# A change to a kernel

A Trainium2 kernel in raw Bass. Each change is traced through the code before it is run; then its result is given, and at the end why.

## The inputs

From the reference program:

~~~python
kernel_name = 'mk_flamingo_gated_d1_seqx_r8_f2a926'
~~~

The reference program's inputs, by name, type and shape:

~~~text
x: float32 [8, 256, 128]
ctx_1024: float32 [8, 512, 128]
mask_BxSxS2_bf1: bool [8, 256, 512]
g_xattn: float32 [1]
g_ffn: float32 [1]
L0_xattn_Wq: float32 [128, 128]
L0_xattn_bq: float32 [128]
L0_xattn_Wk: float32 [128, 128]
L0_xattn_bk: float32 [128]
L0_xattn_Wv: float32 [128, 128]
L0_xattn_bv: float32 [128]
L0_xattn_Wo: float32 [128, 128]
L0_xattn_bo: float32 [128]
L0_ffn_router_w: float32 [128, 16]
L0_ffn_router_b: float32 [16]
L0_ffn_w1: float32 [16, 128, 256]
L0_ffn_b1: float32 [16, 256]
L0_ffn_w2: float32 [16, 256, 128]
L0_ffn_b2: float32 [16, 128]
~~~

## The kernel

This version passes the check below. Parts that the changes do not touch are left out, as marked.

~~~python
from contextlib import ExitStack
import numpy as np
import concourse.bass as bass
from concourse import mybir
F32 = mybir.dt.float32
F32R = mybir.dt.float32r
BF16 = mybir.dt.bfloat16
I32 = mybir.dt.int32
ALU = mybir.AluOpType
ACT = mybir.ActivationFunctionType
AX_X = mybir.AxisListType.X
B, NQ, NK, E = 8, 256, 512, 128
H, D = 16, 8
P = 128
QT, KT = NQ // P, NK // P
G, HG = 4, 4
R = 32
NEXP, TOPK, FF = 16, 4, 256
MT = FF // P
TOK = B * NQ
# ... lines 21 to 26 stand in the diff
EPS = 1e-5
MASKED = 1e30
LN_STEPS = 2 * QT + 2 + 9
GUESS = float(0x5F3759DF - 2 ** 30 - 2 ** 22)
def stack_selectors():
    sel = np.zeros((P, 4, G, P), np.float32)
    for g in range(G):
# ... lines 34 to 38 left out
    ones = np.zeros((P, 1), np.float32)
# ... lines 40 to 42 left out
def build(nc, t):
    ctx = ExitStack()
    with ctx:
        def sb(name, shape, dt=F32):
            return ctx.enter_context(nc.sbuf_tensor(name, shape, dt))
        def sem(name):
            return ctx.enter_context(nc.semaphore(name))
# ... lines 50 to 55 left out
        ident_b = sb("ident_b", [P, P], BF16)
# ... lines 57 to 65 left out
        xn_t = sb("xn_t", [P, NQ])
        q_hi, q_lo = sb("q_hi", [P, NQ], F32R), sb("q_lo", [P, NQ], F32R)
# ... lines 68 to 70 left out
        q_stack = sb("q_stack", [P, 2, G, NQ], F32R)
        q_shift = sb("q_shift", [P, 2, NQ], F32R)
        v_one = sb("v_one", [P, 2, KT, H, R])
        probs = sb("probs", [P, KT, HG * NQ])
        selraw = probs[:, 0:2, :].rearrange("p t n -> p (t n)")
        maskq_u8 = sb("maskq_u8", [P, QT, NK], mybir.dt.uint8)
# ... lines 77 to 82 stand in the diff
        dead = sb("dead", [P, QT, H])
        inv = sb("inv", [P, 2, H])
        attn = sb("attn", [P, QT, E])
        attn_t = sb("attn_t", [P, NQ])
        x_bo = sb("x_bo", [P, QT, E])
        x1 = sb("x1", [P, QT, E])
        xn2 = sb("xn2", [P, QT, E])
        xn2_t = sb("xn2_t", [P, NQ])
        stats = sb("stats", [P, 2, TT, 6])
        meanvar = sb("meanvar", [P, 2, TT, 2])
        rstd = sb("rstd", [P, 2, 3, TT])
        x1_t = sb("x1_t", [P, TOK])
        h_hi, h_lo = sb("h_hi", [P, TOK], F32R), sb("h_lo", [P, TOK], F32R)
        logits = sb("logits", [P, TT, NEXP])
        top8 = sb("top8", [P, TT, 8])
        rt = sb("rt", [P, 4, TT, NEXP])
        rs = sb("rs", [P, 4, TT])
        cw_t = x_sb[0:NEXP, :, :].rearrange("p t f -> p (t f)")
        banks = ctx.enter_context(nc.psum_tensor("banks", [P, 8, CH], F32))
        sc = [banks[:, n, :] for n in range(SC)]
        st = [banks[:, 3, :], banks[:, 4, :]]
        ov = banks[:, 5, 0:NQ]
# ... lines 105 to 115 stand in the diff
        ld_ctx = [sem("ld_ctx0"), sem("ld_ctx1")]
        ld_mask = sem("ld_mask")
        ld_exp = [sem("ld_exp0"), sem("ld_exp1")]
        st_cw, st_out = sem("st_cw"), sem("st_out")
        ld_cw = [sem("ld_cw0"), sem("ld_cw1")]
        ident_ok, zeroed, zeroed_v, sel_ok, tanh_ok, bvo_full, bvo_ok, tgbo_ok = (sem(n) for n in (
            "ident_ok", "zeroed", "zeroed_v", "sel_ok", "tanh_ok", "bvo_full", "bvo_ok", "tgbo_ok"))
        xnt_full, q_full, k_full, v_full, qs_full, ks_full, mt_full, ht_full, at_full, wo_full, x1t_full, lg_full = (
            sem(n + "_full") for n in ("xnt", "q", "k", "v", "qs", "ks", "mt", "ht", "at", "wo", "x1t", "lg"))
        sc_full, max_done, st_full, exp_done, pv_done, heads_out = (sem(n) for n in (
# ... lines 126 to 133 stand in the diff
        rt_step, z_ok, rexp_ok, cw_ok, cwt_full, cwt_ok = (sem(n) for n in (
            "rt_step", "z_ok", "rexp_ok", "cw_ok", "cwt_full", "cwt_ok"))
        w_hi_ok, w_lo_ok, hid_full, gelu_ok, gw_ok, g_hi_ok, g_lo_ok, ff_done, out_ok = (sem(n) for n in (
            "w_hi_ok", "w_lo_ok", "hid_full", "gelu_ok", "gw_ok", "g_hi_ok", "g_lo_ok", "ff_done", "out_ok"))
        WCOLS = FF + MT * E
        HALF = 2 * CH
# ... lines 140 to 153 left out
        def wait_apart(eng, s, n):
            n = n if isinstance(n, int) else eng.to_reg(n)
            eng.wait_ge(ld_x0, 16)
            eng.wait_ge(s, n)
# ... lines 158 to 160 left out
        def _(sp):
# ... lines 162 to 165 left out
            sp.dma_start(cols[:, :], t["cols"]).then_inc(ld_w, 16)
            sp.dma_start(rows[:, :], t["rows"].partition_broadcast(P)).then_inc(ld_w, 16)
            sp.dma_start(maskq_u8[:, :, :], t["maskq"][0].rearrange("(t p) k -> p t k", p=P)).then_inc(ld_mask, 16)
            sp.dma_start(maskt_u8[:, :, :], t["maskt"][0].rearrange("(t p) q -> p t q", p=P)).then_inc(ld_mask, 16)
            sp.dma_start(selraw, t["sel"]).then_inc(ld_sel, 16)
            sp.dma_start(x_sb[:, QT:, :], t["x"][NQ:, :].rearrange("(t p) f -> p t f", p=P)).then_inc(ld_x, 16)
            sp.dma_start(ctx_t[:, 1, :], t["ctx_t"][1]).then_inc(ld_ctx[1], 16)
            sp.dma_start(notfirst[:, :], t["notfirst"].partition_broadcast(P)).then_inc(ld_c, 16)
            sp.dma_start(rw[:, :], t["router_w"]).then_inc(ld_c, 16)
            sp.dma_start(b2[:, :], t["b2"]).then_inc(ld_c, 16)
# ... lines 176 to 182 stand in the diff
            with sp.Fori(0, B - 3, 2) as i:
                for p in range(2):
                    b = i + p
                    wait_apart(sp, v_full, b + 1)
                    sp.dma_start(ctx_t[:, p, :], t["ctx_t"][b + 2]).then_inc(ld_ctx[p], 16)
                    masks(b + 2)
            sp.wait_ge(cwt_ok, 4)
            sp.dma_start(t["cw"], cw_t[:, :]).then_inc(st_cw, 16)
            sp.wait_ge(st_cw, 16)
# ... lines 192 to 199 left out
            with sp.Fori(0, NEXP - 3, 2) as i:
                for p in range(2):
                    next_expert(i + p, p)
            for c in range(4):
                sp.wait_ge(out_ok, c + 1)
                sp.dma_start(t["out"][:, c * CH:(c + 1) * CH], x1_t[:, c * CH:(c + 1) * CH]).then_inc(st_out, 16)
            sp.wait_ge(st_out, 4 * 16)
        @block.gpsimd
        def _(pool):
            def zero_pad(p):
# ... lines 210 to 221 stand in the diff
                bo = tg_bo[:, :].unsqueeze(1).to_broadcast([P, QT, E])
                pool.tensor_tensor(x_bo[:, :, :], x_sb[:, bass.ds(b * QT, QT), :], bo, ALU.add).then_inc(xbo_ok, 1)
            def h_halves(b):
                wait_apart(pool, xn2t_ok, b + 1)
                cols_b = bass.ds(b * NQ, NQ)
                pool.tensor_copy(h_hi[:, cols_b], xn2_t[:, :]).then_inc(hhi_ok, 1)
                wait_apart(pool, hhi_ok, b + 1)
# ... lines 229 to 235 stand in the diff
                for i in range(HG):
                    last = pool.tensor_scalar(k_pad[R * i:R * (i + 1), p, HG * g + i, :], k_stack[R * i:R * (i + 1), g % 2, :],
                                              1.0, 0.0, ALU.mult, ALU.add)
                last.then_inc(pad_ok, 1)
            def batch(b, p):
                mask_bias(b, p)
                for g in range(G):
                    pad(b, p, g)
                wait_apart(pool, pad_ok, b * G + G)
                if not isinstance(b, int) or b >= 2:
                    h_halves(b - 2)
                x_plus_bo(b - 1)
# ... lines 248 to 276 left out
        def _(act):
            act.wait_ge(ld_w, 48)
            act.activation(tgates[:, :], gates, ACT.Tanh).then_inc(tanh_ok, 1)
            def xn_t_copy(b):
                act.wait_ge(xnt_full, b + 1)
                act.activation(xn_t[:, :], misc[bank_of("xn_t")][:, 0:NQ], ACT.Copy).then_inc(xnt_ok, 1)
            def q_hi_half(b):
                act.wait_ge(q_full, b + 1)
                wait(act, qs_full, b * 2)
                act.activation(q_hi[:, :], misc[bank_of("q")][:, 0:NQ], ACT.Identity, bias=cols[:, 0:1]).then_inc(qhi_ok, 1)
            def k_hi_half(b):
                act.wait_ge(k_full, b + 1)
                wait(act, ks_full, b * G)
                act.activation(k_hi[:, :], misc[bank_of("k")], ACT.Identity, bias=cols[:, 1:2]).then_inc(khi_ok, 1)
            def q_stack_out(b, p, n):
                act.wait_ge(qs_full, b * 2 + n + 1)
                bank = bank_of(f"q_stack{n}")
                act.activation(q_stack[:, p, 2 * n:2 * n + 2, :].rearrange("p g q -> p (g q)"), misc[bank],
                               ACT.Copy).then_inc(qs_ok, 1)
            def k_stack_out(b, g):
                act.wait_ge(ks_full, b * G + g + 1)
                if not (isinstance(b, int) and b == 0 and g < 2):
# ... lines 299 to 304 stand in the diff
                    act.wait_ge(pv_done, b * 16 - 16)
                act.activation(v_one[:, p, :, :, 0:D].rearrange("p t h d -> p (t h) d"),
                               misc[bank_of("v")].rearrange("p (h d) -> p h d", d=D), ACT.Copy).then_inc(v_ok, 1)
            def exp(b, g, j):
                kt, pair = j // 2, j % 2
                act.wait_ge(st_full, b * 32 + g * 8 + j + 1)
                if pair == 0:
                    wait(act, pv_done, b * 16 + g * 4 - 3 + kt)
                act.activation(probs[:, kt, pair * CH:(pair + 1) * CH], st[j % 2], ACT.Exp, scale=SCALE).then_inc(exp_done, 1)
# ... lines 314 to 316 left out
            def attn_t_copy(b):
                act.wait_ge(at_full, b + 1)
                bank = bank_of("attn_t")
                act.activation(attn_t[:, :], misc[bank][:, 0:NQ], ACT.Copy).then_inc(attnt_ok, 1)
            def x1_t_copy(b):
                act.wait_ge(x1t_full, b + 1)
                bank = bank_of("x1_t")
                act.activation(xn2_t[:, :], misc[bank][:, 0:NQ], ACT.Copy).then_inc(xn2t_ok, 1)
                act.activation(x1_t[:, bass.ds(b * NQ, NQ)], misc[bank][:, NQ:], ACT.Copy).then_inc(x1t_ok, 1)
            def slots(b, p, before=None, after=None):
                for g in range(G):
                    for j in range(8):
                        exp(b, g, j)
                        if j == 2 and (before or g):
                            if g:
# ... lines 332 to 363 stand in the diff
                slots(i + 1, 0, before=True, after=True)
            slots(B - 1, 1, before=True, after=False)
            heads_copy(B - 1, G - 1)
            attn_t_copy(B - 1)
            x1_t_copy(B - 1)
            act.wait_ge(z_ok, 1)
            act.activation(rt[:, 1, :, :], rt[:, 0, :, :], ACT.Exp).then_inc(rexp_ok, 1)
            def gelu(e, k, p):
# ... lines 372 to 375 left out
                act.activation(gel[k % 2], hid[k % 2].rearrange("p a c -> p (a c)"), ACT.Gelu,
                               bias=w_raw[:, p, WCOLS + mt:WCOLS + mt + 1]).then_inc(gelu_ok, 1)
# ... lines 378 to 393 left out
        def _(dve):
# ... lines 395 to 418 left out
            def ln_x_statistics(lo, hi, part):
                base = 0 if lo == 0 else LN_STEPS
                statistics(0, base, [x_sb[:, n, :] for n in range(lo, hi)], slice(lo, hi), part)
# ... lines 422 to 431 left out
            def ln_x1(b, part):
                if part == 0:
                    dve.wait_ge(x1_ok, b + 1)
                if part < 3:
                    statistics(1, b * LN_STEPS, [x1[:, q, :] for q in range(QT)], slice(0, QT), part)
                else:
                    for q in range(QT):
                        dve.tensor_scalar(xn2[:, q, :], x1[:, q, :], meanvar[:, 1, q, 0:1], rstd[:, 1, 1, q:q + 1],
                                          ALU.subtract, ALU.mult).then_inc(ln_done[1], 1)
            def q_lo_half(b):
                dve.wait_ge(qhi_ok, b + 1)
                dve.scalar_tensor_tensor(out=q_lo[:, :], in0=misc[bank_of("q")][:, 0:NQ], scalar=cols[:, 0:1],
                                         in1=q_hi[:, :].bitcast(F32), op0=ALU.add, op1=ALU.subtract).then_inc(qlo_ok, 1)
            def k_lo_half(b):
                dve.wait_ge(khi_ok, b + 1)
                dve.scalar_tensor_tensor(out=k_lo[:, :], in0=misc[bank_of("k")], scalar=cols[:, 1:2],
                                         in1=k_hi[:, :].bitcast(F32), op0=ALU.add, op1=ALU.subtract).then_inc(klo_ok, 1)
# ... lines 449 to 455 stand in the diff
                                         maxes[:, p, qt, h:h + 1]).then_inc(max_done, 1)
            def minus_max(b, p, g):
                dve.wait_ge(max_done, b * 32 + (g * 8 + 8))
                if not (isinstance(b, int) and b == 0 and g < 2):
                    dve.wait_ge(mt_full, b * 4 + (g - 1))
                m = maxes[:, p, :, HG * g:HG * (g + 1)]
                col = neg_m[:, g % 2, :, :].rearrange("p q (i r) -> p q i r", r=R)
                dve.tensor_scalar(col[:, :, :, 0].bitcast(F32R), m, -1.0, None, ALU.mult).then_inc(negm_hi, 1)
# ... lines 464 to 471 stand in the diff
                    dve.wait_ge(st_full, b * 32 + (g * 8 - 8))
                dve.tensor_tensor(q_shift[:, g % 2, :], misc[bank_of(f"max_t{g}")][:, 0:NQ], q_stack[:, p, g, :].bitcast(F32),
                                  ALU.add).then_inc(qshift_ok, 1)
            def normalise(b, p, q):
                heads = misc[bank_of(f"heads_t{q}")].rearrange("p (h r) -> p h r", r=R)
                dve.wait_ge(ht_full, b * 2 + (q + 1))
                dve.reciprocal(inv[:, 0, :], heads[:, :, D]).then_inc(norm_step, 1)
                dve.tensor_scalar(dead[:, 0, :], maxes[:, p, q, :], -1.0, -MASKED / 2, ALU.mult, ALU.add).then_inc(norm_step, 1)
                dve.wait_ge(norm_step, b * 8 + (q * 4 + 2))
                dve.tensor_scalar(dead[:, 1, :], dead[:, 0, :], 0.0, MASKED, ALU.max, ALU.mult).then_inc(norm_step, 1)
# ... lines 482 to 487 left out
            def residual(b, p):
                dve.wait_ge(wo_full, b + 1)
                dve.wait_ge(xbo_ok, b + 1)
                dve.scalar_tensor_tensor(out=x1[:, :, :].rearrange("p t f -> p (t f)"), in0=misc[bank_of("wo")][:, 0:QT * E],
                                         scalar=tgates[:, 0:1], in1=x_bo[:, :, :].rearrange("p t f -> p (t f)"),
                                         op0=ALU.mult, op1=ALU.add).then_inc(x1_ok, 1)
            def logits_out(b):
                dve.wait_ge(lg_full, b + 1)
                dve.tensor_tensor(logits[:, bass.ds(b * QT, QT), :],
                                  misc[bank_of("logits")][:, 0:QT * NEXP].rearrange("p (t e) -> p t e", e=NEXP),
                                  rb_row.unsqueeze(1).to_broadcast([P, QT, NEXP]), ALU.add).then_inc(lg_ok, 1)
# ... lines 499 to 548 stand in the diff
            dve.wait_ge(ld_w, 48)
            dve.tensor_copy(attn[:, 0, :], cols[:, 3:4].to_broadcast([P, P])).then_inc(bvo_ok, 1)
            q_lo_half(0)
            k_lo_half(0)
            dve.wait_ge(ld_sel, 16)
# ... lines 554 to 561 stand in the diff
            dve.wait_ge(tanh_ok, 1)
            dve.tensor_scalar(tg_bo[:, :], tg_bo[:, :], tgates[:, 0:1], None, ALU.mult).then_inc(tgbo_ok, 1)
# ... lines 564 to 570 stand in the diff
                slots(i + 1, 0, before=True, after=True)
            slots(B - 1, 1, before=True, after=False)
            normalise(B - 1, 1, 0)
            normalise(B - 1, 1, 1)
            residual(B - 1, 1)
            for part in range(4):
                ln_x1(B - 1, part)
            logits_out(B - 1)
# ... lines 579 to 643 left out
        def _(pe):
            def taken(task, b):
                if task.startswith("max_t"):
                    return qshift_ok, b * 4 + (int(task[-1]) + 1)
                if task.startswith("heads_t"):
                    return attn_ok, b * 2 + (int(task[-1]) + 1)
                if task.startswith("q_stack"):
                    return qs_ok, b * 2 + (int(task[-1]) + 1)
                if task.startswith("k_stack"):
                    return ks_ok, b * 4 + (int(task[-1]) + 1)
# ... lines 654 to 661 stand in the diff
                    if not isinstance(at, int) or 0 <= at < B:
                        pe.wait_ge(*taken(before, at))
                        break
                return misc[bank_of(task)]
            def transpose_xn(b):
                bank = misc_bank("xn_t", b)
                pe.wait_ge(ln_done[0], b * 2 + 4)
                for q in range(QT):
                    last = pe.transpose(bank[:, q * P:(q + 1) * P], xn[:, q, :], ident[:, :])
                last.then_inc(xnt_full, 1)
            def project_q(b):
                bank = misc_bank("q", b)
                pe.wait_ge(xnt_ok, b + 2)
                pe.matmul(bank[:, 0:NQ], wqkvo[:, 0, :], xn_t[:, :], start=True, stop=True).then_inc(q_full, 1)
            def project_k(b, p):
                bank = misc_bank("k", b)
                pe.wait_ge(ld_ctx[p], ctx_count(b + 1, p))
                pe.matmul(bank, wqkvo[:, 1, :], ctx_t[:, p, :], start=True, stop=True).then_inc(k_full, 1)
            def project_v(b, p):
                bank = misc_bank("v", b)
                for kt in range(KT):
                    last = pe.matmul(bank[:, kt * E:(kt + 1) * E], ctx_t[:, p, kt * P:(kt + 1) * P], wqkvo[:, 2, :],
                                     start=True, stop=True)
                last.then_inc(v_full, 1)
            def stack_q(b, n):
                bank = misc_bank(f"q_stack{n}", b)
                pe.wait_ge(qlo_ok, b + 2)
                for s in range(2):
                    out, g = bank[:, s * NQ:(s + 1) * NQ], 2 * n + s
                    pe.matmul(out, sel[:, 0, g, :], q_hi[:, :], start=True, stop=False)
                    last = pe.matmul(out, sel[:, 1, g, :], q_lo[:, :], start=False, stop=True)
                last.then_inc(qs_full, 1)
            def stack_k(b, g):
                bank = misc_bank(f"k_stack{g}", b)
                pe.wait_ge(klo_ok, b + 2)
                pe.matmul(bank, sel[:, 2, g, :], k_hi[:, :], start=True, stop=False)
                pe.matmul(bank, sel[:, 3, g, :], k_lo[:, :], start=False, stop=True).then_inc(ks_full, 1)
            def transpose_heads(b, q):
                bank = misc_bank(f"heads_t{q}", b)
                pe.wait_ge(heads_out, b * 4)
                for g in range(G):
                    last = pe.transpose(bank[:, g * P:(g + 1) * P], out_g[:, g, q * P:(q + 1) * P], ident[:, :])
                last.then_inc(ht_full, 1)
            def transpose_attn(b):
                bank = misc_bank("attn_t", b)
                pe.wait_ge(attn_ok, b * 2)
                for q in range(QT):
                    last = pe.transpose(bank[:, q * P:(q + 1) * P], attn[:, q, :], ident[:, :])
                last.then_inc(at_full, 1)
            def project_o(b):
                bank = misc_bank("wo", b)
                pe.wait_ge(attnt_ok, b)
                for q in range(QT):
                    last = pe.matmul(bank[:, q * E:(q + 1) * E], attn_t[:, q * P:(q + 1) * P], wqkvo[:, 3, :],
                                     start=True, stop=True)
                last.then_inc(wo_full, 1)
            def transpose_x1(b):
                bank = misc_bank("x1_t", b)
                pe.wait_ge(ln_done[1], b * 2)
                for q in range(QT):
                    pe.transpose(bank[:, q * P:(q + 1) * P], xn2[:, q, :], ident[:, :])
                for q in range(QT):
                    last = pe.transpose(bank[:, NQ + q * P:NQ + (q + 1) * P], x1[:, q, :], ident[:, :])
                last.then_inc(x1t_full, 1)
            def route(b):
                bank = misc_bank("logits", b)
                pe.wait_ge(xn2t_ok, b)
                for q in range(QT):
# ... lines 730 to 740 stand in the diff
                if k == 0:
                    pe.wait_ge(pad_ok, b * 4 + (g + 1))
                    if g % 2 == 0:
                        pe.wait_ge(qs_ok, b * 2 + (g // 2 + 1))
                before = {0: -1, 1: 0, 2: -2}.get(k, k - SC + 1)
# ... lines 746 to 764 stand in the diff
                    if g == 0:
                        pe.wait_ge(v_ok, b + 1)
                    if isinstance(b, int) and b == 0 and g == 0:
                        pe.wait_ge(tgbo_ok, 1)
                    else:
                        pe.wait_ge(heads_out, b * 4 + g)
                pe.wait_ge(exp_done, b * 32 + (g * 8 + 2 * kt + 2))
                for i in range(HG):
# ... lines 773 to 817 stand in the diff
                            if j == 3:
                                route(b)
            pe.wait_ge(ld_ident, 16)
            transpose_xn(-1)
            pe.wait_ge(ld_w, 48)
            project_q(-1)
            project_k(-1, 0)
            project_v(-1, 0)
            pe.wait_ge(bvo_ok, 1)
# ... lines 827 to 841 stand in the diff
                slots(i, 1, before=True, after=True)
                slots(i + 1, 0, before=True, after=True)
            slots(B - 1, 1, before=True, after=False)
            values(B - 1, 1, G - 1, KT - 1)
            transpose_heads(B, 0)
            transpose_heads(B, 1)
            transpose_attn(B)
            project_o(B)
            transpose_x1(B)
            route(B)
            def hidden(e, k, p):
# ... lines 853 to 859 left out
                for c in range(2):
# ... lines 861 to 863 left out
                    last = pe.matmul(hid[k % 2][:, c, :], w_hi[p][:, w], h_hi[:, h], start=False, stop=True)
                last.then_inc(hid_full, 1)
            def output(e, k, p):
# ... lines 867 to 870 left out
                for c in range(2):
                    g, out = slice(c * CH, (c + 1) * CH), acc[2 * half + c]
                    for wt, gt in ((w_hi, g_lo), (w_lo, g_hi), (w_hi, g_hi)):
                        last = pe.matmul(out, wt[p][:, w], gt[k % 2][:, g], start=False, stop=True, skip_group_check=True)
# ... lines 875 to 887 left out
            for c in range(4):
                for n in range(4):
                    last = pe.transpose(acc[c][0:NEXP, n * P:(n + 1) * P], rt[:, 1, 4 * c + n, :], ident[:, :])
# ... lines 891 to 901 left out
def kernel(x, ctx_1024, mask_BxSxS2_bf1, g_xattn, g_ffn, L0_xattn_Wq, L0_xattn_bq, L0_xattn_Wk, L0_xattn_bk,
# ... lines 903 to 909 left out
    sel, ones = stack_selectors()
# ... lines 911 to 940 left out
~~~

## The check

Each version is built for the chip and then run in the instruction-level simulator with its race detector on. The run must end, and the outputs must be finite and agree with the reference within bounds. A version can fail by a data race, a semaphore race, a deadlock, NaN or inf, wrong values, a read of memory that it has not written, or a refusal by the build. The simulator fills memory that was never written with NaN and refuses most reads of bytes that still belong to an earlier tile.

## Change 1, to the kernel above

~~~diff
--- before.py
+++ after.py
@@ -21,6 +21,7 @@
 TT = TOK // P
 CH = 512
 SC = 3
+EARLY = 12
 UNITS_E = MT * 2
 AHEAD = 3
 SCALE = float(D) ** -0.5
@@ -77,6 +78,10 @@
         maskt_u8 = sb("maskt_u8", [P, KT, NQ], mybir.dt.uint8)
         maskq = sb("maskq", [P, 2, QT, NK], BF16)
         maskt = sb("maskt", [P, 2, KT, NQ], BF16)
+        mask_sum = sb("mask_sum", [P, 2])
+        all_kept = sb("all_kept", [1, 2], I32)
+        minus_masked = sb("minus_masked", [P, 1])
+        ones = sb("ones", [P, 1])
         maxes = sb("maxes", [P, 2, QT, H])
         neg_m = sb("neg_m", [P, 2, QT, P])
         out_g = sb("out_g", [P, G, NQ])
@@ -105,11 +110,13 @@
         misc = [banks[:, 6, :], banks[:, 7, :]]
         hid = [banks[:, 0:2, :], banks[:, 2:4, :]]
         acc = [banks[:, 4 + c, :] for c in range(4)]
-        MISC = [("heads_t0", -1), ("heads_t1", -1), ("max_t1", 0), ("xn_t", 1), ("attn_t", -1), ("q", 1), ("k", 1),
-                ("v", 1), ("q_stack0", 1), ("q_stack1", 1), ("max_t2", 0), ("wo", -1), ("k_stack0", 1),
-                ("k_stack1", 1), ("k_stack2", 1), ("k_stack3", 1), ("max_t3", 0), ("x1_t", -1), ("logits", -1),
-                ("max_t0", 1)]
+        MISC = [("xn_t", 1), ("heads_t0", -1), ("q", 1), ("max_t1", 0), ("heads_t1", -1), ("k", 1), ("v", 1),
+                ("attn_t", -1), ("q_stack0", 1), ("k_stack0", 1), ("q_stack1", 1), ("max_t2", 0), ("k_stack1", 1),
+                ("k_stack2", 1), ("k_stack3", 1), ("wo", -1), ("max_t3", 0), ("x1_t", -1), ("logits", -1), ("max_t0", 1)]
         MISC_AT = {task: n for n, (task, _) in enumerate(MISC)}
+        def scores_at(b, p, g, j):
+            over, n = divmod(g * 8 + j + EARLY, G * 8)
+            return b + over, (p + over) % 2, n // 8, n % 8, over
         def bank_of(task):
             return MISC_AT[task] % 2
         ld_x0, ld_x, ld_w, ld_ident, ld_c, ld_sel = (sem(n) for n in ("ld_x0", "ld_x", "ld_w", "ld_ident", "ld_c", "ld_sel"))
@@ -126,8 +133,9 @@
             "sc_full", "max_done", "st_full", "exp_done", "pv_done", "heads_out"))
         ln_done = [sem("ln1_done"), sem("ln2_done")]
         ln_step = [sem("ln1_step"), sem("ln2_step")]
-        xnt_ok, qhi_ok, qlo_ok, khi_ok, klo_ok, v_ok, qs_ok, ks_ok, pad_ok, mask_ok = (sem(n) for n in (
-            "xnt_ok", "qhi_ok", "qlo_ok", "khi_ok", "klo_ok", "v_ok", "qs_ok", "ks_ok", "pad_ok", "mask_ok"))
+        xnt_ok, qhi_ok, qlo_ok, khi_ok, klo_ok, v_ok, qs_ok, ks_ok, pad_ok, maskq_ok, maskt_ok, flag_ok = (sem(n) for n in (
+            "xnt_ok", "qhi_ok", "qlo_ok", "khi_ok", "klo_ok", "v_ok", "qs_ok", "ks_ok", "pad_ok", "maskq_ok", "maskt_ok",
+            "flag_ok"))
         negm_hi, negm_ok, qshift_ok, norm_step, attn_ok, attnt_ok, xbo_ok, x1_ok, xn2t_ok, x1t_ok, hhi_ok, hlo_ok, lg_ok = (
             sem(n) for n in ("negm_hi", "negm_ok", "qshift_ok", "norm_step", "attn_ok", "attnt_ok", "xbo_ok",
                              "x1_ok", "xn2t_ok", "x1t_ok", "hhi_ok", "hlo_ok", "lg_ok"))
@@ -176,7 +184,8 @@
             for e in range(2):
                 sp.dma_start(w_raw[:, e, :], t["experts"][e]).then_inc(ld_exp[e], 16)
             def masks(b):
-                wait_apart(sp, mask_ok, b * 2)
+                wait_apart(sp, maskq_ok, b)
+                wait_apart(sp, maskt_ok, b)
                 sp.dma_start(maskq_u8[:, :, :], t["maskq"][b].rearrange("(t p) k -> p t k", p=P)).then_inc(ld_mask, 16)
                 sp.dma_start(maskt_u8[:, :, :], t["maskt"][b].rearrange("(t p) q -> p t q", p=P)).then_inc(ld_mask, 16)
             masks(1)
@@ -210,12 +219,10 @@
                 for g in range(G):
                     pool.memset(k_pad[:, p, HG * g:HG * (g + 1), :].bitcast(F32), 0.0).then_inc(zeroed, 1)
             def mask_bias(b, p):
-                pool.wait_ge(ld_mask, b * 32 + 32)
+                wait_apart(pool, ld_mask, b * 32 + 32)
                 if not isinstance(b, int) or b >= 2:
-                    wait_apart(pool, exp_done, b * 32 - 32)
-                    pool.wait_ge(max_done, b * 32 - 32)
-                pool.tensor_scalar(maskq[:, p, :, :], maskq_u8[:, :, :], -1.0, MASKED, ALU.add, ALU.mult).then_inc(mask_ok, 1)
-                pool.tensor_scalar(maskt[:, p, :, :], maskt_u8[:, :, :], -1.0, MASKED, ALU.add, ALU.mult).then_inc(mask_ok, 1)
+                    wait_apart(pool, max_done, b * 32 - 32)
+                pool.tensor_scalar(maskq[:, p, :, :], maskq_u8[:, :, :], -1.0, MASKED, ALU.add, ALU.mult).then_inc(maskq_ok, 1)
             def x_plus_bo(b):
                 if isinstance(b, int) and b == 0:
                     pool.wait_ge(tgbo_ok, 1)
@@ -229,7 +236,7 @@
                 pool.tensor_tensor(h_lo[:, cols_b], xn2_t[:, :], h_hi[:, cols_b].bitcast(F32), ALU.subtract).then_inc(hlo_ok, 1)
             def pad(b, p, g):
                 if g == 0:
-                    pool.wait_ge(mask_ok, b * 2 + 2)
+                    pool.wait_ge(maskq_ok, b + 1)
                 wait_apart(pool, ks_ok, b * G + g + 1)
                 if isinstance(b, int) and b < 2:
                     pool.wait_ge(zeroed, b * G + g + 1)
@@ -299,6 +306,11 @@
                     act.wait_ge(pad_ok, b * G + g - 1)
                 bank = bank_of(f"k_stack{g}")
                 act.activation(k_stack[:, g % 2, :], misc[bank], ACT.Identity, bias=cols[:, 2:3]).then_inc(ks_ok, 1)
+            def mask_bias_t(b, p):
+                act.wait_ge(ld_mask, b * 32 + 32)
+                act.activation(maskt[:, p, :, :].rearrange("p t q -> p (t q)"), maskt_u8[:, :, :].rearrange("p t q -> p (t q)"),
+                               ACT.Identity, scale=MASKED, bias=minus_masked[:, :],
+                               accum_out=mask_sum[:, p:p + 1]).then_inc(maskt_ok, 1)
             def v_out(b, p):
                 act.wait_ge(v_full, b + 1)
                 if not isinstance(b, int) or b >= 2:
@@ -332,32 +344,39 @@
                                 heads_copy(b, g - 1)
                             else:
                                 heads_copy(b - 1, G - 1)
+                        if g == 0 and after:
+                            if j == 3:
+                                xn_t_copy(b + 1)
+                            if j == 4:
+                                mask_bias_t(b + 1, 1 - p)
+                            if j == 5:
+                                q_hi_half(b + 1)
+                            if j == 7:
+                                k_hi_half(b + 1)
                         if g == 1:
-                            if j == 0 and after:
-                                xn_t_copy(b + 1)
-                            if j == 1 and before:
+                            if j == 1 and after:
+                                v_out(b + 1, 1 - p)
+                            if j == 2 and before:
                                 attn_t_copy(b - 1)
-                            if j == 2 and after:
-                                q_hi_half(b + 1)
-                            if j == 3 and after:
-                                k_hi_half(b + 1)
-                            if j == 4 and after:
-                                v_out(b + 1, 1 - p)
-                            if j in (5, 6) and after:
-                                q_stack_out(b + 1, 1 - p, j - 5)
-                        if g == 2 and 1 <= j <= 4 and after:
-                            k_stack_out(b + 1, j - 1)
-                        if g == 3 and j == 1 and before:
+                            if j in (3, 5) and after:
+                                q_stack_out(b + 1, 1 - p, (j - 3) // 2)
+                            if j in (4, 6, 7) and after:
+                                k_stack_out(b + 1, {4: 0, 6: 1, 7: 2}[j])
+                        if g == 2 and j == 0 and after:
+                            k_stack_out(b + 1, 3)
+                        if g == 3 and j == 2 and before:
                             x1_t_copy(b - 1)
             xn_t_copy(0)
             q_hi_half(0)
             k_hi_half(0)
-            act.wait_ge(zeroed_v, 4)
+            act.wait_ge(zeroed_v, 6)
             v_out(0, 0)
             q_stack_out(0, 0, 0)
+            k_stack_out(0, 0)
             q_stack_out(0, 0, 1)
-            for g in range(G):
+            for g in range(1, G):
                 k_stack_out(0, g)
+            mask_bias_t(0, 0)
             slots(0, 0, before=False, after=True)
             with act.Fori(1, B - 2, 2) as i:
                 slots(i, 1, before=True, after=True)
@@ -449,7 +468,7 @@
             def row_max(b, p, g, k):
                 qt, i = k // HG, k % HG
                 if g == 0 and k == 0:
-                    dve.wait_ge(mask_ok, b * 2 + 1)
+                    dve.wait_ge(maskq_ok, b + 1)
                 wait_apart(dve, sc_full, b * 32 + (g * 8 + k + 1))
                 h = HG * g + i
                 dve.tensor_tensor_reduce(sc[k % SC], sc[k % SC], maskq[:, p, qt, :], 1.0, -3.0e38, ALU.add, ALU.max,
@@ -464,8 +483,11 @@
                 dve.wait_ge(negm_hi, b * 4 + (g + 1))
                 dve.scalar_tensor_tensor(out=col[:, :, :, 1], in0=m, scalar=-1.0, in1=col[:, :, :, 0], op0=ALU.mult,
                                          op1=ALU.subtract).then_inc(negm_ok, 1)
-            def shift(b, p, g):
+            def shift(b, p, g, flag=None):
                 dve.wait_ge(mt_full, b * 4 + (g + 1))
+                if flag is not None:
+                    dve.tensor_scalar(all_kept[0:1, flag:flag + 1], misc[bank_of(f"max_t{g}")][0:1, NQ:NQ + 1], 0.0, None,
+                                      ALU.is_equal).then_inc(flag_ok, 1)
                 if g % 2 == 0:
                     dve.wait_ge(qs_ok, b * 2 + (g // 2 + 1))
                 if not (isinstance(b, int) and b == 0 and g < 2):
@@ -499,50 +521,41 @@
             def slots(b, p, before=None, after=None):
                 for g in range(G):
                     last = g == G - 1 and not after
-                    for k in range(8):
-                        if not last:
+                    for j in range(8):
+                        at_b, at_p, at_g, k, over = scores_at(b, p, g, j)
+                        if not over or after:
+                            row_max(at_b, at_p, at_g, k)
+                            if k == 7:
+                                minus_max(at_b, at_p, at_g)
+                        if j == 6 and not last:
                             if g < G - 1:
-                                row_max(b, p, g + 1, k)
+                                shift(b, p, g + 1, 1 - p if g == 1 and after else None)
                             else:
-                                row_max(b + 1, 1 - p, 0, k)
-                        if k == 7 and not last:
-                            if g < G - 1:
-                                minus_max(b, p, g + 1)
-                            else:
-                                minus_max(b + 1, 1 - p, 0)
+                                shift(b + 1, 1 - p, 0)
                         if g == 0:
-                            if not before and k < 3:
-                                if k == 0:
-                                    dve.wait_ge(ld_x, 16)
-                                ln_x_statistics(QT, TT, k)
-                            if k == 3 and after:
+                            if j == 0 and after:
                                 ln_x(b + 1)
-                            if k == 5 and before:
+                            if j == 4 and before:
                                 normalise(b - 1, 1 - p, 0)
-                            if k == 7 and before:
+                            if j == 6 and after:
+                                q_lo_half(b + 1)
+                            if j == 7 and before:
                                 normalise(b - 1, 1 - p, 1)
-                        if g == 1 and after:
-                            if k == 3:
-                                q_lo_half(b + 1)
-                            if k == 5:
-                                k_lo_half(b + 1)
+                        if g == 1 and j == 0 and after:
+                            k_lo_half(b + 1)
                         if g == 2 and before:
-                            if k == 0:
+                            if j == 2:
                                 residual(b - 1, 1 - p)
-                            if k in (1, 2, 3, 4):
-                                ln_x1(b - 1, k - 1)
-                        if g == 3 and before:
-                            if k == 5:
-                                logits_out(b - 1)
-                    if not last:
-                        if g < G - 1:
-                            shift(b, p, g + 1)
-                        else:
-                            shift(b + 1, 1 - p, 0)
+                            if j in (3, 4, 5, 7):
+                                ln_x1(b - 1, min(j - 3, 3))
+                        if g == 3 and before and j == 4:
+                            logits_out(b - 1)
             dve.wait_ge(ld_x0, 16)
             for part in range(3):
                 ln_x_statistics(0, QT, part)
             ln_x(0)
+            dve.memset(minus_masked[:, :], -MASKED).then_inc(zeroed_v, 1)
+            dve.memset(ones[:, :], 1.0).then_inc(zeroed_v, 1)
             dve.memset(neg_m[:, :, :, :], 0.0).then_inc(zeroed_v, 1)
             dve.wait_ge(ld_ident, 16)
             dve.tensor_copy(ident_b[:, :], ident[:, :]).then_inc(ident_ok, 1)
@@ -554,8 +567,11 @@
             dve.tensor_copy(sel[:, :, :, :].rearrange("p m g r -> p (m g r)"), selraw).then_inc(sel_ok, 1)
             for p in range(2):
                 dve.memset(v_one[:, p, :, :, :], 0.0).then_inc(zeroed_v, 1)
-            dve.wait_ge(zeroed_v, 3)
+            dve.wait_ge(zeroed_v, 5)
             dve.memset(v_one[:, :, :, :, D:D + 1].rearrange("p a t h r -> p (a t h) r"), 1.0).then_inc(zeroed_v, 1)
+            dve.wait_ge(ld_x, 16)
+            for part in range(3):
+                ln_x_statistics(QT, TT, part)
             dve.wait_ge(bvo_full, 1)
             dve.tensor_tensor(tg_bo[:, :], banks[:, 5, 0:E], rows[:, 0:E], ALU.add).then_inc(bvo_ok, 1)
             dve.wait_ge(bvo_ok, 2)
@@ -564,7 +580,10 @@
             for k in range(8):
                 row_max(0, 0, 0, k)
             minus_max(0, 0, 0)
-            shift(0, 0, 0)
+            row_max(0, 0, 1, 0)
+            shift(0, 0, 0, 0)
+            for k in range(1, EARLY - 8):
+                row_max(0, 0, 1, k)
             slots(0, 0, before=False, after=True)
             with dve.Fori(1, B - 2, 2) as i:
                 slots(i, 1, before=True, after=True)
@@ -654,8 +673,6 @@
                 return {"xn_t": xnt_ok, "attn_t": attnt_ok, "q": qlo_ok, "k": klo_ok, "v": v_ok, "wo": x1_ok,
                         "x1_t": x1t_ok, "logits": lg_ok}[task], b + 1
             def misc_bank(task, b):
-                if task == "heads_t0" and not isinstance(b, int):
-                    return misc[bank_of(task)]
                 for n in range(MISC_AT[task] - 2, -2 * len(MISC), -2):
                     before, other = MISC[n % len(MISC)]
                     at = b + (n // len(MISC) + other)
@@ -730,11 +747,14 @@
                     last = pe.matmul(bank[:, q * NEXP:(q + 1) * NEXP], xn2_t[:, q * P:(q + 1) * P], rw[:, :],
                                      start=True, stop=True)
                 last.then_inc(lg_full, 1)
-            def transpose_max(b, g):
+            def transpose_max(b, g, flag=None):
                 bank = misc_bank(f"max_t{(g + 1) % G}", b)
                 pe.wait_ge(negm_ok, b * 4 + (g + 2))
                 for q in range(QT):
                     last = pe.transpose(bank[:, q * P:(q + 1) * P], neg_m[:, (g + 1) % 2, q, :], ident[:, :])
+                if flag is not None:
+                    pe.wait_ge(maskt_ok, b + 2)
+                    last = pe.matmul(bank[0:1, NQ:NQ + 1], mask_sum[:, flag:flag + 1], ones[:, :], start=True, stop=True)
                 last.then_inc(mt_full, 1)
             def scores(b, p, g, k):
                 qt, i = k // HG, k % HG
@@ -746,19 +766,20 @@
                 wait(pe, max_done, b * 32 + (g * 8 + before))
                 pe.matmul(sc[k % SC], q_stack[:, p, g, qt * P:(qt + 1) * P], k_pad[:, p, HG * g + i, :],
                           start=True, stop=True).then_inc(sc_full, 1)
-            def scores_t(b, p, g, j):
+            def scores_t(b, p, g, j, masked):
                 kt, pair = j // 2, j % 2
                 if j == 0:
                     pe.wait_ge(qshift_ok, b * 4 + (g + 1))
                     if g == 0:
-                        pe.wait_ge(mask_ok, b * 2 + 2)
+                        pe.wait_ge(maskt_ok, b + 1)
                 wait(pe, exp_done, b * 32 + (g * 8 + j - 1))
-                pe.matmul(st[j % 2], ident_b[:, :], maskt[:, p, kt, :].unsqueeze(1).to_broadcast([P, 2, NQ]),
-                          start=True, stop=False)
+                if masked:
+                    pe.matmul(st[j % 2], ident_b[:, :], maskt[:, p, kt, :].unsqueeze(1).to_broadcast([P, 2, NQ]),
+                              start=True, stop=False)
                 for s in range(2):
                     last = pe.matmul(st[j % 2][:, s * NQ:(s + 1) * NQ],
                                      k_pad[:, p, HG * g + 2 * pair + s, kt * P:(kt + 1) * P], q_shift[:, g % 2, :],
-                                     start=False, stop=s == 1)
+                                     start=not masked, stop=not masked or s == 1)
                 last.then_inc(st_full, 1)
             def values(b, p, g, kt):
                 if kt == 0:
@@ -773,45 +794,49 @@
                     last = pe.matmul(ov[R * i:R * (i + 1), :], v_one[:, p, kt, HG * g + i, :],
                                      probs[:, kt, i * NQ:(i + 1) * NQ], start=kt == 0, stop=kt == KT - 1)
                 last.then_inc(pv_done, 1)
-            SCORES_AT = {0: [0], 1: [1, 2], 2: [3], 3: [4, 5], 4: [6], 5: [7]}
             def slots(b, p, before=None, after=None):
+                wait_apart(pe, flag_ok, b + 1)
+                kept = pe.value_load(all_kept[0:1, p:p + 1])
+                with pe.If(kept > 0):
+                    batch(b, p, before, after, masked=False)
+                with pe.If(kept < 1):
+                    batch(b, p, before, after, masked=True)
+            def batch(b, p, before, after, masked):
                 for g in range(G):
                     last = g == G - 1 and not after
                     for j in range(8):
-                        if j == 7 and not last:
-                            transpose_max(b, g)
-                        scores_t(b, p, g, j)
-                        for k in SCORES_AT.get(j, []):
-                            if g < G - 1:
-                                scores(b, p, g + 1, k)
-                            elif after:
-                                scores(b + 1, 1 - p, 0, k)
+                        if j == 5 and not last:
+                            transpose_max(b, g, 1 - p if g == 1 and after else None)
+                        scores_t(b, p, g, j, masked)
+                        at_b, at_p, at_g, k, over = scores_at(b, p, g, j)
+                        if not over or after:
+                            scores(at_b, at_p, at_g, k)
                         if j == 1 and g:
                             values(b, p, g - 1, KT - 1)
                         if j == 1 and not g and before:
                             values(b - 1, 1 - p, G - 1, KT - 1)
                         if j in (3, 5, 7):
                             values(b, p, g, (j - 3) // 2)
-                        if g == 0 and before and j in (3, 5):
-                            transpose_heads(b, (j - 3) // 2)
+                        if g == 0:
+                            if j == 2 and after:
+                                transpose_xn(b)
+                            if j in (3, 5) and before:
+                                transpose_heads(b, (j - 3) // 2)
+                            if j == 4 and after:
+                                project_q(b)
+                            if j == 6 and after:
+                                project_k(b, 1 - p)
                         if g == 1:
                             if j == 0 and after:
-                                transpose_xn(b)
+                                project_v(b, 1 - p)
                             if j == 1 and before:
                                 transpose_attn(b)
-                            if j == 2 and after:
-                                project_q(b)
-                            if j == 3 and after:
-                                project_k(b, 1 - p)
-                            if j == 4 and after:
-                                project_v(b, 1 - p)
-                            if j in (5, 6) and after:
-                                stack_q(b, j - 5)
-                        if g == 2:
-                            if j == 0 and before:
-                                project_o(b)
-                            if 1 <= j <= 4 and after:
-                                stack_k(b, j - 1)
+                            if j in (2, 4) and after:
+                                stack_q(b, (j - 2) // 2)
+                            if j in (3, 5, 6, 7) and after:
+                                stack_k(b, {3: 0, 5: 1, 6: 2, 7: 3}[j])
+                        if g == 2 and j == 1 and before:
+                            project_o(b)
                         if g == 3 and before:
                             if j == 1:
                                 transpose_x1(b)
@@ -827,15 +852,19 @@
             pe.matmul(banks[:, 5, 0:E], attn[:, 0, :], wqkvo[:, 3, :], start=True, stop=True).then_inc(bvo_full, 1)
             pe.wait_ge(sel_ok, 1)
             stack_q(-1, 0)
+            stack_k(-1, 0)
             stack_q(-1, 1)
-            for g in range(G):
+            for g in range(1, G):
                 stack_k(-1, g)
             for k in range(8):
                 scores(0, 0, 0, k)
-            pe.wait_ge(zeroed_v, 1)
-            transpose_max(-1, 3)
+            scores(0, 0, 1, 0)
+            pe.wait_ge(zeroed_v, 3)
+            transpose_max(-1, 3, 0)
+            for k in range(1, EARLY - 8):
+                scores(0, 0, 1, k)
             pe.wait_ge(ident_ok, 1)
-            pe.wait_ge(zeroed_v, 4)
+            pe.wait_ge(zeroed_v, 6)
             slots(0, 0, before=False, after=True)
             pe.wait_ge(ld_c, 48)
             with pe.Fori(1, B - 2, 2) as i:
~~~

### Trace

**Step 1. The hunks, in order.**
- `EARLY = 12` is added.
- SBUF buffers `mask_sum`, `all_kept`, `minus_masked` and `ones` are added.
- `MISC` becomes a new list of 20 tasks on two PSUM banks, and `scores_at` is new.
- `mask_ok` splits into `maskq_ok` and `maskt_ok`; `flag_ok` is new.
- SP `masks` waits on both semaphores.
- Pool `mask_bias` writes only `maskq`, and its `exp_done` wait goes. `pad` waits on `maskq_ok`.
- ACT gains `mask_bias_t`, and its slot positions and prologue are rearranged.
- DVE `row_max` waits on `maskq_ok`, `shift` may write a flag, and slots and prologue are rearranged.
- `misc_bank` loses its `heads_t0` exception.
- PE `transpose_max` may sum the mask, `scores_t` takes `masked`, and `slots` loads the flag and branches into `batch`. The prologue runs 12 scores ahead.

**Step 2. The mask sum.** ACT computes `scale=MASKED, bias=minus_masked` on 0/1 bytes, as one fused multiply-add. A kept element gives exactly 0 and a masked one gives -1e30. The total over 128*1024 elements is at most about 1.3e35, which is finite in fp32. ACT passes `act.wait_ge(zeroed_v, 6)` first. The increments are minus_masked, ones, neg_m, two v_one and the final v_one, which makes 6. Both constants are written in time, and PE's wait for 3 covers `ones` and `neg_m`.

**Step 3. Unmasked scores.** Two matmuls write the two halves of one bank, each with start=True and stop=True. The Trainium skill's PSUM page says that start clears bits and not data, so the first half survives the second start. This holds.

**Step 4. Does dropping the Pool `exp_done` wait expose `k_pad` or `maskt`?** `pad(b)` overwrites buffers that `scores_t(b-2)` read. It waits on `ks_ok`, which ACT raises in slots(b-1), after all exps of b-2, each behind `st_full`. `max_done` covers the plain scores. `maskt[1-p]` is rewritten by ACT at slots(b) after the exps of b-1. Both are ordered.

**Step 5. The mask loads.** `masks(1)` waits for `maskt_ok` 1, which the ACT prologue gives. `masks(b+2)` waits for counts b+2, which slots(b) gives at g=0 j=4. The byte buffers are not overwritten early, and `ld_mask` is never met by a later batch's load.

**Step 6. Does the PE order match `MISC`?** Indices: 0 xn_t, 1 heads_t0, 2 q, 3 max_t1, 4 heads_t1, 5 k, 6 v, 7 attn_t, 8 q_stack0, 9 k_stack0, 10 q_stack1, 11 max_t2, 12-14 k_stack1-3, 15 wo, 16 max_t3, 17 x1_t, 18 logits, 19 max_t0. PE at g=0: j2 xn, j3 heads0, j4 q, j5 max_t1 then heads1, j6 k. At g=1: v, attn, q_stack0, k_stack0, q_stack1, max_t2, k_stack1, k_stack2, k_stack3. Then come wo, max_t3, x1, logits and max_t0. The orders agree.

**Step 7. First trip, slots(0).** The prologue runs scores 0 to 11. At j, both PE and DVE take score j+12. max_t1 at j5 needs `negm_ok` 2, which follows score 15 at DVE j3. project_k at j6 needs `qshift_ok` 2. DVE gives it at j6 after row_max of score 18, which PE issues in j6 before project_k. project_v at g=1 j0 needs `qlo_ok` 2, from DVE j6. max_t2 with the flag needs `maskt_ok` 2, from ACT g=0 j4. heads_t1 is absent because `before` is False. This trip advances.

**Step 8. A symbolic trip, slots(1) inside `pe.Fori(1, B - 2, 2)`: what does heads_t1 wait for?** `misc_bank("heads_t1", b)` starts at n = 4-2 = 2, which is `("q", 1)`. Then `at = b + (0 + 1)`, which is not an int, so `pe.wait_ge(*taken("q", b+1))` is issued. `taken` gives `qlo_ok` at (b+1)+1, so with b=1 the threshold is 3. The increments are `q_lo_half(0)` in the prologue and `q_lo_half(1)` in slots(0), so the count stands at 2. The third is `q_lo_half(2)`, in DVE slots(1).

**Step 9. When can DVE reach it?** The DVE line is `if j == 6 and after: q_lo_half(b + 1)`. In that iteration `row_max(at_b, at_p, at_g, k)` comes first. `scores_at(1, 1, 0, 6)` gives index 18, so g=2, k=2, and the wait is `sc_full` >= 32+16+3 = 51.

PE in slots(1) has issued 32+12 scores on entry and one for each of j=0..5, so 50. In j5 its order is `transpose_max`, `scores_t`, `scores` (the 50th), `values`, then `transpose_heads(b, 1)`. The 51st score belongs to j6, behind `transpose_heads`.

**Step 10. Can anything break the circle?** PE stands at `qlo_ok` >= 3; only `q_lo_half(2)` raises it there; DVE stands at `sc_full` >= 51; only PE's j6 score raises it. DVE issues in program order as the Trainium skill states (strict FIFO), and PE cannot pass its own wait to issue the later scores. ACT's `q_hi_half(2)` at j5 does complete, after `st_full` of j5, so q is ready, but it raises `qhi_ok` and not `qlo_ok`. The masked and unmasked branches call the same `batch`, so the flag does not matter. The earlier waits of slots(1) are all met: heads_t0 by `heads_out` 4 and `qshift_ok` 5, and max_t1 by `attn_ok` 1 from DVE j4. The circle is therefore reached.

**Step 11. The remaining places.** `all_kept[1-p]` is rewritten after `mt_full` of slots(b), later than PE's load for b-1, and PE loads behind `flag_ok`. For b=1, xn_t waits on `lg_ok` >= 0, which is empty. The earlier user max_t3 of batch 0 was consumed before `qshift_ok` 4, which PE waited for in scores_t of group 3. The register use of `value_load` and `If` rests on builder behaviour not printed.

**Step 12. Weighing.** The build is not seen to object, and no race is found in the prologue or slots(0). The circle between PE at heads_t1 and DVE at row_max of score 18 in batch 1 occurs on every schedule. The forecast is a hang in the second batch.

Verdict before the run: it deadlocks (chance of passing: 4 in 100).

### Result

The version deadlocked.

~~~text
DeadlockException: Deadlock detected!
simulate(): machine quiescent with 11 timeline(s) still parked — deadlock:
  Core 0: DVE waits for PE, PE waits for DVE.
  The program has branches, so an instruction said to be still to come may never run.
  Core 0: DVE is stuck at I-1786 (CustomDveAnt, kernel.py:474): sc_full (Sem135) is 50 and must be >= 51. PE I-3599 (Matmult, kernel.py:767) adds 1 on each pass of its loop, and PE is stuck in that loop at I-3702; 167 more instructions would add to it.
  Core 0: PE is stuck at I-3702 (EventSemaphore, just before kernel.py:720): qlo_ok (Sem147) is 2 and must be >= 3. DVE I-1793 (TensorScalarPtr, kernel.py:462) would add 1, but comes 5 instructions after I-1786, where DVE is stuck; 1 more instruction would add to it.
  Core 0: ACT is stuck at I-696 (EventSemaphore, just before kernel.py:325): st_full (Sem137) is 38 and must be >= 39. PE I-3595 (Matmult, kernel.py:780) adds 1 on each pass of its loop, and PE is stuck in that loop at I-3702; 191 mor
~~~

## Trying a fix

Steps 8 to 10 found this circle. DVE's `sc_full` 50 against 51 is score 18 of batch 1; PE's `qlo_ok` 2 against 3 is heads_t1 waiting for `q_lo_half(2)`. That call must precede DVE's j=6 `row_max`; j=5 supplies this without reordering `MISC`.

~~~diff
--- before.py
+++ after.py
@@ -538,5 +538,5 @@
                             if j == 4 and before:
                                 normalise(b - 1, 1 - p, 0)
-                            if j == 6 and after:
+                            if j == 5 and after:
                                 q_lo_half(b + 1)
                             if j == 7 and before:
~~~

PE issues its j=5 score before `transpose_heads(b, 1)`, so DVE passes `row_max`. ACT's `q_hi_half` at j=5 needs only `q_full` from PE's j=4 and exps already fed, so `qlo_ok` reaches 3. Counts and space stay unchanged. The other `MISC` handovers, recounted over a middle trip, find their releases earlier. A race in later batches, or trouble from the new branches and the mask sum, could still have been hidden. Chance of passing: 77 in 100.

The patched version passed the check.

The run confirms that moving `q_lo_half` cures the circle and that the check finds no second fault behind it; it was not run on a chip. The patch keeps `MISC` and gives up no part of the change.

"must precede" is too strong: `transpose_heads(b, 1)` behind PE's `j` = 6 score would do too, by the code. "needs only `q_full`" omits `wait(act, qs_full, b * 2)`, which the previous batch met.

## Why change 1 failed

A wait for a shared bank is safe only if everything ahead of its release, on the releasing engine's queue, can finish without work that stands behind the wait. The rule follows from the waits in the code and from each engine's program order.

The older `MISC` put `heads_t1` after `max_t0` on that bank, whose `qshift_ok` count came a group earlier.

A chip would hang too: the waits are unsatisfiable, which the Trainium skill's page on debugging hangs lists as a cause.

The trace in hindsight. Steps 8 to 10 decided it, and they hold. ACT parked at `st_full` 38 against 39 also fits step 10: its `j` = 5 work is done and it waits for `j` = 6.

One side step is false. Step 5 says of both counts "which slots(b) gives at g=0 j=4"; that holds for `maskt_ok` only, since `maskq_ok` is raised by Pool's `mask_bias`, whose call sites are partly left out. The deadlock does not rest on it.

The first result settles that `slots(0)` advances, as step 7 held. The pass of the patched version shows that `value_load` and `If` build and run through all the batches with outputs within bounds, which meets step 11's doubt so far; which branch each batch took it does not show.

To carry over. When a change reorders tasks that share a PSUM bank or moves an engine's work relative to them, find for each bank wait the instruction that raises it, then check that everything before that instruction on its own queue needs nothing issued after the wait, directly or through another engine.
